# A change to a kernel

A Trainium2 kernel in Tile. Each change is traced through the code before it is run; then its result is given, and at the end why.

## The inputs

The reference program's inputs, by name, type and shape:

~~~text
x: float32 [32, 128, 128]
ctx_1024: float32 [32, 128, 128]
mask_1x1xSxS2_if1: int32 [1, 1, 128, 128]
L0_attn_w_qkv: float32 [384, 128]
L0_attn_w_out: float32 [128, 128]
L0_xattn_Wq: float32 [128, 128]
L0_xattn_bq: float32 [128]
L0_xattn_Wk: float32 [128, 128]
L0_xattn_bk: float32 [128]
L0_xattn_Wv: float32 [128, 128]
L0_xattn_bv: float32 [128]
L0_xattn_Wo: float32 [128, 128]
L0_xattn_bo: float32 [128]
L0_ffn_Wq: float32 [128, 128]
L0_ffn_Wk: float32 [128, 128]
L0_ffn_Wv: float32 [128, 128]
L0_ffn_Wo: float32 [128, 128]
L0_ffn_Wff: float32 [128, 128]
L1_attn_w_qkv: float32 [128, 384]
L1_xattn_Wq: float32 [128, 128]
L1_xattn_bq: float32 [128]
L1_xattn_Wk: float32 [128, 128]
L1_xattn_bk: float32 [128]
L1_xattn_Wv: float32 [128, 128]
L1_xattn_bv: float32 [128]
L1_xattn_Wo: float32 [128, 128]
L1_xattn_bo: float32 [128]
L1_ffn_W_up: float32 [64, 1024]
L1_ffn_A_up: float32 [64, 64, 32]
L1_ffn_B_up: float32 [64, 64, 32]
L1_ffn_scale_up: float32 [1]
L1_ffn_bias_up: float32 [4096]
L1_ffn_W_down: float32 [64, 4096]
L1_ffn_A_down: float32 [64, 32, 64]
L1_ffn_B_down: float32 [64, 32, 64]
L1_ffn_scale_down: float32 [1]
L1_ffn_bias_down: float32 [1024]
L2_attn_w_in: float32 [384, 128]
L2_attn_b_in: float32 [384]
L2_attn_conv_w: float32 [384, 3]
L2_attn_conv_b: float32 [384]
L2_attn_w1: float32 [64, 33]
L2_attn_b1: float32 [64]
L2_attn_w2: float32 [256, 64]
L2_attn_b2: float32 [256]
L2_attn_filt_bias: float32 [2, 128]
L2_attn_filt_decay: float32 [2, 128]
L2_attn_w_out: float32 [128, 128]
L2_attn_b_out: float32 [128]
L2_xattn_W_q: float32 [128, 128]
L2_xattn_b_q: float32 [128]
L2_xattn_W_k: float32 [128, 128]
L2_xattn_b_k: float32 [128]
L2_xattn_W_v: float32 [128, 128]
L2_xattn_b_v: float32 [128]
L2_xattn_W_out: float32 [128, 128]
L2_xattn_b_out: float32 [128]
L2_ffn_W1: float32 [512, 128]
L2_ffn_b1: float32 [512]
L2_ffn_W2: float32 [128, 512]
L2_ffn_b2: float32 [128]
L2_ffn_scale: float32 []
L3_attn_Wq: float32 [128, 1024]
L3_attn_Wk: float32 [128, 1024]
L3_attn_Wv: float32 [128, 1024]
L3_attn_W_pre_th: float32 [16, 16]
L3_attn_W_post_th: float32 [16, 16]
L3_attn_mem_k: float32 [16, 4, 64]
L3_attn_mem_v: float32 [16, 4, 64]
L3_attn_head_scale_params: float32 [1, 16, 1, 1]
L3_attn_Wg: float32 [128, 1024]
L3_attn_bg: float32 [1024]
L3_attn_Wo: float32 [1024, 128]
L3_xattn_wq: float32 [128, 128]
L3_xattn_bq: float32 [128]
L3_xattn_wk: float32 [128, 128]
L3_xattn_bk: float32 [128]
L3_xattn_wv: float32 [128, 128]
L3_xattn_bv: float32 [128]
L3_ffn_Wqkv: float32 [6, 128, 3072]
L3_ffn_q_scale: float32 [6, 64]
L3_ffn_k_scale: float32 [6, 64]
L3_ffn_Wo: float32 [6, 1024, 128]
L3_ffn_ln_g: float32 [6, 128]
L3_ffn_ln_b: float32 [6, 128]
L3_ffn_W1: float32 [6, 128, 682]
L3_ffn_b1: float32 [6, 682]
L3_ffn_W2: float32 [6, 341, 128]
L3_ffn_b2: float32 [6, 128]
~~~

## The kernel

This version passes the check below. Parts that the changes do not touch are left out, as marked.

~~~python
import math
from contextlib import ExitStack
import ml_dtypes
import numpy as np
import concourse.bacc as bacc
import concourse.bass as bass
import concourse.tile as tile
from concourse import mybir
from concourse.bass_utils import run_bass_kernel_spmd
from concourse.masks import make_identity
F32 = mybir.dt.float32
BF16 = mybir.dt.bfloat16
I32 = mybir.dt.int32
U32 = mybir.dt.uint32
# ... lines 15 to 17 left out
PSUM = bass.MemoryType.PSUM
DRAM = bass.MemoryType.DRAM
NB = 32
S = 128
D = 128
EPS = 1e-5
DEPTH = 6
# ... lines 25 to 83 left out
def _rows(i):
    out = {}
    for name, key in (("L0x_bv", "L0_xattn_bv"), ("L0x_bo", "L0_xattn_bo"), ("L1x_bv", "L1_xattn_bv"),
                      ("L1x_bo", "L1_xattn_bo"), ("L2a_bout", "L2_attn_b_out"), ("L2x_bv", "L2_xattn_b_v"),
                      ("L2x_bo", "L2_xattn_b_out"), ("L3x_bv", "L3_xattn_bv")):
        out[name] = np.asarray(i[key])
# ... lines 90 to 92 left out
def _constants():
    p = np.arange(128)
# ... lines 95 to 97 left out
    lin = (np.arange(128) / f(127)).astype(f)
    pe = np.sin((lin[:, None] * np.arange(33, dtype=f)[None, :] * f(10.0)).astype(f)).astype(f).T
    c["pe"] = np.stack([pe[:, ::-1], pe], axis=1)
    c["tw"] = np.broadcast_to(np.stack([lin[::-1], lin])[None], (128, 2, 128))
    small = [
        (p[:, None] % 32 // 8 == np.arange(4)),
        (p[:, None] // 32 == np.arange(4)),
        (p[:, None] // 64 == np.arange(2)),
        (p[:, None] % 32),
        (p[:, None] % 64),
        (p[:, None] // 4 == np.arange(32)),
        (p[:, None] // 2 == np.arange(64)),
        (p[:, None] % 8 == np.arange(8)),
        (p[:, None] == 2 * np.arange(8) + 1),
        (p[:, None] == np.arange(4)),
    ]
    c["small"] = np.concatenate([a.astype(f) for a in small], axis=1)
# ... lines 115 to 120 left out
    ], axis=1).astype(f)
    q, k = p[:, None], p[None, :]
    causal = np.where(k > q, f(-125.0), f(0.0))
    band = np.where((k > q) | (q > k + 32), f(-1.0e30), f(0.0))
    c["half"] = np.concatenate([np.tile(causal, (1, 4)), np.tile(band, (1, 4))], axis=1).astype(bf)
    a, ib, j = (p % 8)[:, None, None], np.arange(16)[None, :, None], np.arange(132)[None, None, :]
    c["mem"] = np.where(8 * ib + a < j - 4, f(FMASK), f(0.0)).reshape(128, 16 * 132)
    hide = np.full((128, 1360), -1.0e30, f)
    for ib in range(16):
        w = 32 * (ib // 4) + 36
        at = (0, 144, 416, 832)[ib // 4] + (ib % 4) * w
        hide[:, at:at + w] = np.where((8 * ib + p % 8)[:, None] < np.arange(w)[None] - 4, f(-1.0e30), f(0.0))
# ... lines 133 to 138 stand in the diff
    t = p.astype(f)
    fr = t[:, None] * inv[None, :]
    fr = np.concatenate([fr, fr], -1)
    base = ((half + f(0.4 * 64)) / f(1.4 * 64)).astype(f)
    power = (t - 64) / f(16)
    sc = np.power(base[None, :], power[:, None]).astype(f)
    sc = np.concatenate([sc, sc], -1)
    sgn = np.where(np.arange(64) < 32, f(-1), f(1))
    cos, sin = np.cos(fr).astype(f), (np.sin(fr) * sgn).astype(f)
    c["rot"] = np.stack([np.stack([cos * sc, sin * sc], 1), np.stack([cos / sc, sin / sc], 1)], 1).astype(f)
# ... lines 149 to 151 left out
for _n, _w in (("m4", 4), ("r4", 4), ("h2", 2), ("j32", 1), ("j64", 1), ("g32", 32), ("t64", 64), ("a8", 8),
# ... lines 153 to 155 left out
BIG = {n: j for j, n in enumerate(("anti", "shift", "bd", "lup", "ldn"))}
def _layout(i):
    mats, cols, rows = _mats(i), _cols(i), _rows(i)
    a = {
        "x": i["x"], "ctx": i["ctx_1024"],
        "mask": np.asarray(i["mask_1x1xSxS2_if1"]).reshape(128, 128),
        "mats": np.stack(list(mats.values()), axis=1),
        "cols": np.stack(list(cols.values()), axis=1),
        "rows": np.stack(list(rows.values()))[None],
    }
    wu = np.asarray(i["L1_ffn_W_up"]).reshape(64, 8, 128).transpose(2, 1, 0)
    a["wup"] = wu
    wd = np.asarray(i["L1_ffn_W_down"]).reshape(64, 64, 64).transpose(1, 2, 0)
    a["wdn"] = np.concatenate([wd, wd], axis=0)
    bu = np.asarray(i["L1_ffn_bias_up"]).reshape(64, 64)
    a["bup"] = np.concatenate([bu, bu], axis=0)
# ... lines 172 to 181 stand in the diff
    z = np.zeros((128, 4), b2.dtype)
    z[:, 0] = b2
    a["lb"] = np.stack([np.asarray(i["L2_ffn_b1"]), z.reshape(512)])
    a["aw"] = np.concatenate([np.asarray(i[f"L3_attn_W{n}"]) for n in "qkvg"], axis=1)
    a["awo"] = np.asarray(i["L3_attn_Wo"]).reshape(8, 128, 128).transpose(1, 0, 2)
    a["abg"] = np.asarray(i["L3_attn_bg"]).reshape(1, 1024)
    pre = np.repeat(np.asarray(i["L3_attn_W_pre_th"]).T, 8, axis=0)
    post = np.repeat(np.asarray(i["L3_attn_W_post_th"]).T, 8, axis=0)
    hs = np.broadcast_to(np.asarray(i["L3_attn_head_scale_params"]).reshape(1, 16), (128, 16))
    a["ath"] = np.concatenate([pre, post, hs], axis=1)
    a["abgT"] = np.asarray(i["L3_attn_bg"]).reshape(8, 128).T
    mv = np.asarray(i["L3_attn_mem_v"]).transpose(1, 0, 2).reshape(4, 1024)
    a["amvr"] = np.tile(np.concatenate([mv, np.zeros_like(mv)]), (16, 1))
    a["amk"] = np.asarray(i["L3_attn_mem_k"]).transpose(1, 0, 2).reshape(4, 1024)
    a["amv"] = np.asarray(i["L3_attn_mem_v"]).transpose(1, 0, 2).reshape(4, 1024)
    a["dqkv"] = i["L3_ffn_Wqkv"]
    a["dwo"] = np.asarray(i["L3_ffn_Wo"]).reshape(DEPTH, 8, 128, 128).transpose(0, 2, 1, 3)
# ... lines 199 to 201 left out
    w2 = np.concatenate([w2, np.asarray(i["L3_ffn_b2"])[:, None], np.zeros((DEPTH, 384 - 342, 128), w2.dtype)], axis=1)
    a["dw2"] = w2.reshape(DEPTH, 3, 128, 128).transpose(0, 2, 1, 3)
    qs = np.stack([np.asarray(i["L3_ffn_q_scale"]), np.asarray(i["L3_ffn_k_scale"])], axis=1)
    a["dqs"] = np.stack([qs, np.concatenate([qs[..., 32:], qs[..., :32]], -1)], axis=2).reshape(1, DEPTH * 256)
    a.update(_constants())
    return {n: np.ascontiguousarray(v) for n, v in a.items()}, list(mats), list(cols), list(rows)
class General:
    def __init__(self, ctx, tc, i, out, names):
# ... lines 210 to 212 left out
        self.mat_at = {n: j for j, n in enumerate(mats)}
        self.col_at = {n: j for j, n in enumerate(cols)}
        self.row_at = {n: j for j, n in enumerate(rows)}
        cp = self.cp = ctx.enter_context(tc.tile_pool(name="const", bufs=1))
        self.X = cp.tile([128, NB, 128], F32, name="X")
        self.load_x()
        def load(key, dt=F32, eng=None):
            src = i[key]
            t = cp.tile(list(src.shape), dt, name=key)
            (eng or nc.scalar).dma_start(out=t, in_=src)
            return t
        self.half = load("c_half", BF16)
        self.small = load("c_small")
        self.cols = load("cols")
        self.rows = load("rows")
        self.big = load("c_big")
        self.ident = cp.tile([128, 128], F32, name="ident")
# ... lines 230 to 237 left out
        self.mv = cp.tile([128, NB, 2], F32, name="mv")
        self.rstd = cp.tile([128, NB], F32, name="rstd")
# ... lines 240 to 243 left out
    def pools(self, es, pre=""):
        self.sp = es.enter_context(self.tc.tile_pool(name=pre + "small", bufs=4))
        self.ps2 = es.enter_context(self.tc.tile_pool(name=pre + "ps2", bufs=2, space=PSUM))
        self.ps1 = es.enter_context(self.tc.tile_pool(name=pre + "ps1", bufs=4, space=PSUM))
    general = True
    def run(self):
        for b in range(NB):
            self.stats(self.X[:, b, :], b)
        with self.tc.tile_pool(name="ctxT", bufs=1) as cx:
# ... lines 253 to 264 left out
    def some_mats(self, cx, lo, hi):
        self.mat_lo = lo
        self.mats = cx.tile([128, hi - lo, 128], F32, name="mats")
        for a, b in ((0, min(8, hi - lo)), (8, hi - lo)):
            if b > a:
                self.nc.scalar.dma_start(out=self.mats[:, a:b, :], in_=self.i["mats"][:, lo + a:lo + b, :])
    def col(self, n):
        j = self.col_at[n]
        return self.cols[:, j:j + 1]
    def row(self, n):
        return self.rows[0:1, self.row_at[n], :]
    def sm(self, n):
        a, b = SMALL[n]
        return self.small[:, a:b]
    def bg(self, n):
        return self.big[:, BIG[n], :]
    def p1(self, shape, name="p1"):
        return self.ps1.tile(shape, F32, tag="p1", name=name)
    def p2(self, shape, name="p2"):
        return self.ps2.tile(shape, F32, tag="p2", name=name)
    def mm(self, out, lhsT, rhs, start=True, stop=True):
        self.nc.tensor.matmul(out, lhsT=lhsT, rhs=rhs, start=start, stop=stop)
    def stats(self, src, b):
        st = self.sp.tile([128, 6], F32, tag="bnst", name="bnst")
        self.nc.vector.bn_stats(st, src)
        self.nc.vector.bn_aggr(self.mv[:, b, :], st)
# ... lines 291 to 294 left out
    def norm4(self, wk, src, b4, name="xn"):
        xn = wk.tile([128, 4, 128], F32, tag=name, name=name)
# ... lines 297 to 301 left out
    def trans4(self, wk, t, name="xnT"):
# ... lines 303 to 311 left out
    def context(self, cx):
        nc = self.nc
        self.ctxT = cx.tile([128, NB * 128], F32, name="ctxT")
        with self.tc.tile_pool(name="ctxin", bufs=2) as wk:
# ... lines 316 to 322 left out
    def mha(self, pre, cross, scale, causal=False, mask=None, out=True):
        nc, tc = self.nc, self.tc
        ob = f"{pre}_bo" in self.row_at
        with ExitStack() as es:
# ... lines 327 to 331 left out
            if mask is not None:
                mi = one.tile([128, 128], I32, name="mi")
                nc.sync.dma_start(out=mi, in_=mask)
                keep = one.tile([128, 128], F32, name="keep")
# ... lines 336 to 428 left out
    def l0_ffn(self):
        nc, tc = self.nc, self.tc
        scale = 128.0 ** -0.5
# ... lines 432 to 519 left out
    def top2(self, wk, logits, kind, G, L, tmask, jmul, jcol, M, n2):
        nc = self.nc
        v8 = wk.tile([128, 8], F32, tag="v8" + kind, name="v8")
        nc.vector.max(v8, logits)
        i8 = wk.tile([128, 8], U32, tag="i8" + kind, name="i8")
        nc.vector.max_index(i8, v8, logits)
        val = wk.tile([128, 2, 2], F32, tag="val" + kind, name="val")
# ... lines 527 to 533 left out
        R = wk.tile([128, 2, G, 2], F32, tag="R" + kind, name="R")
        nc.vector.tensor_tensor(R, val.unsqueeze(2).to_broadcast([128, 2, G, 2]),
                                tmask.unsqueeze(1).unsqueeze(3).to_broadcast([128, 2, G, 2]), ALU.mult)
        pr = self.p1([128, 2, G * 2], "pr")
        self.mm(pr.rearrange("p w g -> p (w g)"), L, R.rearrange("p w g k -> p (w g k)"))
        idx = wk.tile([128, G * 2], U32, tag="idx" + kind, name="idx")
        nc.vector.tensor_scalar(idx, pr[:, 0, :], jmul, jcol, ALU.mult, ALU.add)
        gate = wk.tile([128, G * 2, n2], F32, tag="gate" + kind, name="gate")
# ... lines 542 to 544 left out
    def gather(self, out, table, idx):
        self.nc.gpsimd.indirect_dma_start(
            out=out, out_offset=None, in_=table, in_offset=bass.IndirectOffsetOnAxis(ap=idx, axis=0))
    def l1_ffn(self):
        nc, tc, i = self.nc, self.tc, self.i
        with ExitStack() as es:
            wk = es.enter_context(tc.tile_pool(name="L1f", bufs=2))
            one = es.enter_context(tc.tile_pool(name="L1f1", bufs=1))
            gp = es.enter_context(tc.tile_pool(name="L1fg", bufs=8))
            wup = one.tile([128, 8, 64], F32, name="wup")
            nc.sync.dma_start(out=wup, in_=i["wup"])
            bup = one.tile([128, 64], F32, name="bup")
            nc.sync.dma_start(out=bup, in_=i["bup"])
            bdn = one.tile([128, 128], F32, name="bdn")
            nc.sync.dma_start(out=bdn, in_=i["bdn"])
            wdn = one.tile([128, 64, 64], F32, name="wdn")
            nc.sync.dma_start(out=wdn, in_=i["wdn"])
# ... lines 562 to 564 left out
            for blk in range(4):
                xn8 = wk.tile([128, 8, 128], F32, tag="xn8", name="xn8", bufs=1)
                xT8 = wk.tile([128, 8, 128], F32, tag="xT8", name="xT8", bufs=1)
                for j in range(8):
                    b = 8 * blk + j
                    nc.vector.tensor_scalar(xn8[:, j, :], self.X[:, b, :], self.mv[:, b, 0:1],
                                            self.rstd[:, b:b + 1], ALU.subtract, ALU.mult)
                for q in range(2):
                    p = self.p1([128, 4, 128])
                    for j in range(4):
                        nc.tensor.transpose(p[:, j, :], xn8[:, 4 * q + j, :], self.ident)
                    nc.scalar.copy(xT8[:, 4 * q:4 * q + 4, :], p)
                lp = self.p1([128, 64], "lp")
                xT = xT8.rearrange("d b (n s) -> d (b n) s", s=8)
                for s8 in range(8):
                    self.mm(lp, xT[:, :, s8], wup[:, s8, :], start=s8 == 0, stop=s8 == 7)
                lg = wk.tile([128, 64], F32, tag="lg", name="lg")
                nc.vector.tensor_copy(lg, lp)
                idx, gate = self.top2(wk, lg, "u", 32, self.bg("lup"), self.sm("g32"), 32.0, self.sm("j32"),
                                      self.sm("r4"), 4)
                for j in range(8):
                    hf, t0 = j % 2, 16 * (j // 2)
                    bdx = wk.tile([128, 16, 4, 8], F32, tag="bdx", name="bdx")
                    xr = wk.tile([128, 4, 4, 32], F32, tag="xr", name="xr")
                    nc.gpsimd.tensor_copy(xr, xn8[:, j, :].rearrange("p (d c) -> p d c", d=4).unsqueeze(2)
                                          .to_broadcast([128, 4, 4, 32]))
                    p = self.p1([128, 4, 16, 8])
                    for d4 in range(4):
                        nc.tensor.transpose(p[:, d4].rearrange("p n s -> p (n s)"),
                                            xr[:, d4].rearrange("p r c -> p (r c)"), self.ident)
                    keep = self.bg("bd").rearrange("p (n s) -> p n s", s=8).unsqueeze(1)
                    nc.vector.tensor_tensor(bdx.rearrange("p n d s -> p d n s"), p,
                                            keep.to_broadcast([128, 4, 16, 8]), ALU.mult)
                    gts = []
                    tp = self.p1([128, 4, 2, 64], "tp")
                    for g4 in range(4):
# ... lines 601 to 607 stand in the diff
                    tb = wk.tile([128, 8, 4, 64], F32, tag="tb", name="tb")
                    nc.vector.tensor_tensor(
                        tb, tp.rearrange("p g k c -> p (g k) c").unsqueeze(2).to_broadcast([128, 8, 4, 64]),
                        gate[:, 8 * j:8 * j + 8, :].unsqueeze(3).to_broadcast([128, 8, 4, 64]), ALU.mult)
                    hp = self.p2([128, 16, 64], "hp")
                    for g4 in range(4):
                        o = hp[64 * hf:64 * hf + 64, 4 * g4:4 * g4 + 4, :]
                        for k in range(2):
                            self.mm(o, gts[g4][:, k, 0:64], tb[:, 2 * g4 + k], start=k == 0, stop=k == 1)
                    h = slice(64 * hf, 64 * hf + 64)
                    ht = wk.tile([128, 16, 64], F32, tag="ht", name="ht")
                    nc.vector.scalar_tensor_tensor(ht[h], hp[h], self.col("scale_up")[h],
                                                   bup[h].unsqueeze(1).to_broadcast([64, 16, 64]), ALU.mult, ALU.add)
                    nc.scalar.activation(hbd[h, t0:t0 + 16, hf, :], ht[h], AF.Gelu)
                lp = self.p1([128, 64], "lp")
                hT = hbd.rearrange("p t f c -> p (t f) c")
                for c in range(64):
                    self.mm(lp, hT[:, :, c], wdn[:, c, :], start=c == 0, stop=c == 63)
                lg = wk.tile([128, 64], F32, tag="lg", name="lg")
                nc.vector.tensor_copy(lg, lp)
                idx, gate = self.top2(wk, lg, "d", 64, self.bg("ldn"), self.sm("t64"), 64.0, self.sm("j64"),
                                      self.sm("h2"), 2)
                yT = wk.tile([32, 2, 4, 64, 8], F32, tag="yT", name="yT", bufs=1)
                for t8 in range(8):
                    gts = []
                    tp = self.p1([128, 8, 2, 32], "tp")
                    for u in range(8):
# ... lines 635 to 641 stand in the diff
                    nc.vector.tensor_tensor(
                        tb, tp.rearrange("p g k c -> p (g k) c").unsqueeze(2).to_broadcast([128, 16, 2, 32]),
                        gate[:, 16 * t8:16 * t8 + 16, :].unsqueeze(3).to_broadcast([128, 16, 2, 32]), ALU.mult)
                    yp = self.p1([32, 8, 64], "yp")
                    for u in range(8):
                        for k in range(2):
                            self.mm(yp[:, u, :], gts[u][:, k, 32:64], tb[:, 2 * u + k], start=k == 0, stop=k == 1)
                    yv = yp.rearrange("p t (f d s) -> p f d t s", f=2, d=4)
                    for f in range(2):
                        nc.scalar.copy(yT[:, f, :, 8 * t8:8 * t8 + 8, :], yv[:, f])
                for j in range(8):
                    hf, t0 = j % 2, 16 * (j // 2)
                    b = 8 * blk + j
                    y = self.p1([128, 128], "y")
                    for d4 in range(4):
                        self.mm(y[:, 32 * d4:32 * d4 + 32], yT[:, hf, d4, t0:t0 + 16, :].rearrange("p t s -> p (t s)"),
                                self.ident[0:32, 0:32])
                    t = wk.tile([128, 128], F32, tag="yb", name="yb")
                    nc.vector.scalar_tensor_tensor(t, y, self.col("scale_down"), bdn, ALU.mult, ALU.add)
                    self.addx(b, t)
    def l2_attn(self):
        nc, tc, i = self.nc, self.tc, self.i
        with ExitStack() as es:
            wk = es.enter_context(tc.tile_pool(name="L2a", bufs=2))
            one = es.enter_context(tc.tile_pool(name="L2a1", bufs=1))
            dr = es.enter_context(tc.tile_pool(name="L2ad", bufs=1, space=DRAM))
            flt = dr.tile([2, 128, 256], F32, name="flt")
            with tc.tile_pool(name="L2af", bufs=1) as fp:
# ... lines 670 to 682 left out
                nc.vector.tensor_scalar(arg, ap, self.col("L2a_b1")[0:64], 10.0, ALU.add, ALU.mult)
# ... lines 684 to 695 left out
                for n in range(2):
                    hp = self.p1([128, 128], "hp1")
# ... lines 698 to 712 left out
            for b4 in range(NB // 4):
                xnT = self.trans4(wk, self.norm4(wk, self.X, b4))
                for c in range(3):
# ... lines 716 to 721 left out
                    nc.scalar.activation(cv, pad[:, :, 0:128], AF.Identity, bias=self.col(f"L2a_cb{c}"),
                                         scale=self.col(f"L2a_cw{c}0"))
# ... lines 724 to 726 left out
                    tp = self.p1([128, 4, 128], "tp")
# ... lines 728 to 739 left out
            for n, (src, gate, dst) in enumerate(((V, X0, X0), (X0, X1, X1))):
                for c in range(8):
                    T = tz.tile([128, 16, 128], F32, tag="T", name="T")
# ... lines 743 to 745 left out
                    yp = self.p1([128, 16, 32], "yp")
# ... lines 747 to 758 left out
    def l2_ffn(self):
        nc, tc, i = self.nc, self.tc, self.i
        sc4 = self.col("scale_lora")[0:4]
        with ExitStack() as es:
# ... lines 763 to 777 left out
            for b4 in range(NB // 4):
                xn = self.norm4(wk, self.X, b4)
# ... lines 780 to 788 left out
                tp = self.p1([4, 4, 128], "tp")
# ... lines 790 to 793 left out
                for j in range(4):
                    x = xnT[:, 128 * j:128 * j + 128]
                    hp = self.p1([128, 4, 128], "hp")
# ... lines 797 to 812 left out
    def l3_xattn(self):
        nc, tc = self.nc, self.tc
        scale = 128.0 ** -0.5
# ... lines 816 to 1002 left out
        nc.scalar.activation(th, gp, AF.Tanh, scale=0.5)
# ... lines 1004 to 1026 left out
    def l3_ffn(self):
        nc, tc, i = self.nc, self.tc, self.i
        with ExitStack() as es:
            one = es.enter_context(tc.tile_pool(name="L3f1", bufs=1))
            wt = es.enter_context(tc.tile_pool(name="L3fw", bufs=2))
# ... lines 1032 to 1045 left out
            for l in range(DEPTH):
# ... lines 1047 to 1056 left out
                tab = wt.tile([128, 2, 2, 64], F32, tag="tab", name="tab")
                nc.vector.tensor_tensor(tab.rearrange("p w c d -> p (w c d)"), p, rot, ALU.mult)
                with tc.tile_pool(name=f"L3fa{l}", bufs=2) as wk:
                    self.band_layer(wk, Z, zs2, va2, wqkv, wo, tab)
                with tc.tile_pool(name=f"L3ff{l}", bufs=2) as wk:
# ... lines 1062 to 1144 left out
    def gated_layer(self, wk, Z, l, w1, w2):
# ... lines 1146 to 1158 left out
        for b4 in range(NB // 4):
            xn = wk.tile([128, 4, 128], F32, tag="xn", name="xn")
            for j in range(4):
                b = 4 * b4 + j
                for src, o in ((Z[:, b, 0:64], 0), (H[:, b, :], 64)):
                    nc.vector.tensor_scalar(xn[:, j, o:o + 64], src, self.mv[:, b, 0:1], self.rstd[:, b:b + 1],
                                            ALU.subtract, ALU.mult)
            p = self.p1([128, 512])
            for j in range(4):
                nc.tensor.transpose(p[:, 128 * j:128 * j + 128], xn[:, j, :], self.ident)
            xT = wk.tile([128, 512], F32, tag="xT", name="xT")
            nc.scalar.activation(xT, p, AF.Identity, bias=self.col(f"L3f_b{l}"), scale=self.col(f"L3f_g{l}"))
            us = []
            for c in range(3):
                m = min(128, 341 - 128 * c)
                gp = self.p1([128, 512], "gp")
                self.mm(gp[0:m], w1[:, 341 + 128 * c:341 + 128 * c + m], xT)
                g = wk.tile([128, 512], F32, tag="g", name="g")
                nc.scalar.activation(g[0:m], gp[0:m], AF.Gelu, bias=self.col(f"L3f_b1{l}1{c}")[0:m])
                ap = self.p1([128, 512], "ap")
                self.mm(ap[0:m], w1[:, 128 * c:128 * c + m], xT)
                u = wk.tile([128, 512], F32, tag=f"u{c}", name=f"u{c}")
                nc.vector.scalar_tensor_tensor(u[0:m], ap[0:m], self.col(f"L3f_b1{l}0{c}")[0:m], g[0:m],
                                               ALU.add, ALU.mult)
                us.append((u, m))
# ... lines 1184 to 1193 left out
class Fast(General):
    LOW, HIGH = 1.0e-20, 1.0e25
    general = False
    def __init__(self, *a):
        super().__init__(*a)
        nc, cp = self.nc, self.cp
        self.cert = cp.tile([128, 2, 16], F32, name="cert")
        nc.vector.memset(self.cert, 1.0)
        self.bandT = cp.tile([128, 4, 128], BF16, name="bandT")
        nc.gpsimd.memset(self.bandT, 0.0)
        for sign, base in ((1, 0), (-1, 32)):
            nc.gpsimd.affine_select(out=self.bandT, in_=self.bandT, pattern=[[0, 4], [sign, 128]],
                                    compare_op=ALU.is_ge, fill=-1.0e30, base=base, channel_multiplier=-sign)
# ... lines 1207 to 1226 stand in the diff
        with ExitStack() as es:
# ... lines 1228 to 1234 stand in the diff
            self.l3_ffn()
    def look(self, recip):
        for f, op in enumerate((ALU.min, ALU.max)):
            self.nc.vector.tensor_reduce(self.cert[:, f, self.ncert:self.ncert + 1], recip, AX.XY, op)
        self.ncert += 1
    def verdict(self):
        nc = self.nc
        ext = self.cp.tile([128, 2], F32, name="ext")
        nc.vector.tensor_reduce(ext[:, 0:1], self.cert[:, 0, :], AX.X, ALU.min)
        nc.vector.tensor_reduce(ext[:, 1:2], self.cert[:, 1, :], AX.X, ALU.max)
# ... lines 1245 to 1251 left out
        with self.tc.tile_pool(name="psv", bufs=1, space=PSUM) as ps:
# ... lines 1253 to 1256 left out
    def prepared(self, wk, bank, pre, kind):
        nc = self.nc
        st = {"pre": pre, "kind": kind, "cross": kind in ("cross", "masked"), "out": kind != "plain"}
        if kind in ("causal", "masked"):
            drop = wk.tile([128, 4, 128], BF16, tag="drop", name="drop", bufs=1)
            if kind == "masked":
                mi = wk.tile([128, 128], I32, tag="mi", name="mi", bufs=1)
                nc.sync.dma_start(out=mi, in_=self.i["mask"])
                keep = wk.tile([128, 128], F32, tag="keep", name="keep", bufs=1)
                nc.vector.tensor_scalar(keep, mi, 0, None, ALU.not_equal)
                nc.vector.tensor_scalar(keep, keep, 1.0, 1.0e30, ALU.subtract, ALU.mult)
                p = bank([128, 128], "mp")
                nc.tensor.transpose(p, keep, self.ident)
# ... lines 1270 to 1276 left out
        if st["cross"]:
            st["qb"] = qb = wk.tile([128, 4], F32, tag="qb", name="qb")
            nc.vector.tensor_scalar(qb, self.sm("m4"), self.col(f"{pre}_bq"), None, ALU.mult)
# ... lines 1280 to 1293 left out
    def stream(self, stages, context=False):
        nc, tc = self.nc, self.tc
        M = NB * len(stages)
        with ExitStack() as es:
            wk = es.enter_context(tc.tile_pool(name="st", bufs=2))
            one = es.enter_context(tc.tile_pool(name="st1", bufs=1))
            p2 = es.enter_context(tc.tile_pool(name="stp2", bufs=2, space=PSUM))
            pa = es.enter_context(tc.tile_pool(name="stpa", bufs=2, space=PSUM))
            p1 = es.enter_context(tc.tile_pool(name="stp1", bufs=2, space=PSUM))
            def bank(shape, name):
                return p1.tile(shape, F32, tag="b", name=name)
# ... lines 1305 to 1314 left out
            T, G, E = {}, {}, {}
            def diagonal(t, groups, step):
                return bass.AP(t.tensor, t.offset, [list(t.ap[0]), [4 * step, groups], [step + 8, 4], [1, 8]])
            def normed(g):
                b = slice(4 * (g % 8), 4 * (g % 8) + 4)
                st = T[g // 8]
                v = wk.tile([128, 4], F32, tag="var", name="var")
                nc.vector.tensor_scalar(v, self.mv[:, b, 1], EPS, None, ALU.add)
                rstd = self.rsqrt(wk, v, "n")
                xn = wk.tile([128, 4, 128], F32, tag="xn", name="xn")
# ... lines 1325 to 1335 left out
                    nc.tensor.transpose(p[:, j, :], G[g]["xn"][:, j, :], self.ident)
# ... lines 1337 to 1339 left out
            def projected(g):
                st, s = T[g // 8], G[g]
                pre, cross, xnT = st["pre"], st["cross"], s["xnT"]
# ... lines 1343 to 1375 left out
            def scores(n):
                st, s, j = T[n // NB], G[n // 4], n % 4
                scale = (128.0 if st["kind"] == "keys" else 8.0) ** -0.5
# ... lines 1379 to 1421 left out
            def outputs(n):
# ... lines 1423 to 1426 left out
                tp = bank([128, 2, 2, 2, 2, 4, 8], "tp")
# ... lines 1428 to 1487 left out
            def second(g):
                st, s = T[g // 8], G[g]
                if st["kind"] == "keys":
                    z = unit(s, "z1")
                    p = bank([128, 4, 128], "zp")
                    for j in range(4):
                        nc.tensor.transpose(p[:, j, :], z[:, j, :], self.ident)
                    s["zT"] = wk.tile([128, 4, 128], F32, tag="zT", name="zT")
                    nc.scalar.copy(s["zT"], p)
            def third(g):
                st, s = T[g // 8], G[g]
# ... lines 1499 to 1503 left out
            def last(g):
                st, s = T[g // 8], G[g]
                if st["kind"] == "keys":
                    z = unit(s, "z1")
                    nc.scalar.activation(z, z, AF.Gelu)
# ... lines 1509 to 1511 left out
                del G[g]
            def context_group(g):
                t = wk.tile([128, 4, 128], F32, tag="ct", name="ct")
                nc.sync.dma_start(out=t, in_=self.i["ctx"][4 * g:4 * g + 4].rearrange("b s d -> s b d"))
                p = bank([128, 4, 128], "cp")
                for j in range(4):
                    nc.tensor.transpose(p[:, j, :], t[:, j, :], self.ident)
                nc.scalar.copy(self.ctxT[:, 512 * g:512 * g + 512], p.rearrange("p b s -> p (b s)"))
            for t in range(-4, M + 12):
                for fn, at in ((last, 9), (third, 7), (second, 6), (closed, 5), (features, 4)):
                    n = t - at
                    if n >= 0 and n % 4 == 3 and n < M:
                        fn(n // 4)
                n = t - 2
                if 0 <= n < M and n % 2 == 1:
                    outputs(n)
                if 0 <= t - 1 < M:
                    values(t - 1)
                if 0 <= t < M:
                    scores(t)
                for fn, ahead in ((projected, 1), (turned, 2), (normed, 4)):
                    n = t + ahead
                    if 0 <= n < M and n % 4 == 0:
                        if fn is normed and n % NB == 0:
                            T[n // NB] = self.prepared(wk, bank, *stages[n // NB])
                        fn(n // 4)
                if context and 0 <= t < NB and t % 4 == 2:
                    context_group(t // 4)
    def rsqrt(self, wk, v, name):
        nc, n = self.nc, v.shape[-1]
        y = wk.tile([128, n], F32, tag="ry" + name, name="ry")
        t = wk.tile([128, n], F32, tag="rt" + name, name="rt")
        yi = y.bitcast(I32)
        nc.vector.tensor_scalar(yi, v.bitcast(I32), 1, None, ALU.logical_shift_right)
        nc.vector.tensor_scalar(yi, yi, -1.0, 1597463007.0, ALU.mult, ALU.add)
        for _ in range(3):
            nc.vector.tensor_tensor(t, y, y, ALU.mult)
            nc.vector.scalar_tensor_tensor(t, t, -0.5, v, ALU.mult, ALU.mult)
            nc.vector.scalar_tensor_tensor(y, t, 1.5, y, ALU.add, ALU.mult)
        return y
    def l3_ffn(self):
        if self.general:
            return super().l3_ffn()
        nc, tc, i = self.nc, self.tc, self.i
        N, G = DEPTH * NB, DEPTH * NB // 4
        with ExitStack() as es:
            one = es.enter_context(tc.tile_pool(name="L3f1", bufs=1))
            wt = es.enter_context(tc.tile_pool(name="L3fw", bufs=2))
            wk = es.enter_context(tc.tile_pool(name="L3f", bufs=2))
            p2 = es.enter_context(tc.tile_pool(name="L3fp2", bufs=3, space=PSUM))
            p1 = es.enter_context(tc.tile_pool(name="L3fp1", bufs=2, space=PSUM))
            def bank(shape, name):
                return p1.tile(shape, F32, tag="b", name=name)
            def banks(shape, name):
                return p2.tile(shape, F32, tag="b", name=name)
# ... lines 1567 to 1578 left out
            for b in range(NB):
                nc.vector.tensor_scalar(Z[:, b, :], self.X[:, b, :], self.mv[:, b, 0:1], self.rstd[:, b:b + 1],
                                        ALU.subtract, ALU.mult)
            W, S, F = {}, {}, {}
            def weights(l):
# ... lines 1584 to 1595 left out
                tab = wt.tile([128, 2, 2, 64], F32, tag="tab", name="tab")
# ... lines 1597 to 1606 left out
            def queries(n):
                wqkv, tab = W[n // NB][0], W[n // NB][4]
# ... lines 1609 to 1650 left out
            def scores(n):
# ... lines 1652 to 1654 left out
                for f in range(2):
# ... lines 1656 to 1664 left out
                    nc.scalar.activation(P.rearrange("p h q -> p (h q)"), sc.rearrange("p e c q -> p (e c q)"), AF.Exp,
                                         scale=8.0)
# ... lines 1667 to 1700 left out
            def ff_norm(g):
# ... lines 1702 to 1707 left out
                mv = wk.tile([128, 4, 2], F32, tag="fmv", name="fmv")
# ... lines 1709 to 1714 left out
                rstd = self.rsqrt(wk, v, "f")
                xn = wk.tile([128, 4, 128], F32, tag="xn", name="xn", bufs=1)
# ... lines 1717 to 1724 left out
                    nc.tensor.transpose(p[:, 128 * j:128 * j + 128], F[g]["xn"][:, j, :], self.ident)
                xT = wk.tile([128, 512], F32, tag="xT", name="xT", bufs=1)
# ... lines 1727 to 1779 left out
    def l3_attn(self):
# ... lines 1781 to 1784 left out
        with ExitStack() as es:
# ... lines 1786 to 1839 left out
            X, S = {}, {}
# ... lines 1841 to 1912 left out
            def ranked(n):
# ... lines 1914 to 1917 left out
                for ib in range(7, 14):
# ... lines 1919 to 1921 left out
                    R = ib - 6
# ... lines 1923 to 1957 left out
            def spread(n):
# ... lines 1959 to 1974 left out
                vp = self.p2([128, 1024], "vp")
                for u in range(2):
                    c = slice(512 * u, 512 * u + 512)
# ... lines 1978 to 1980 left out
            def gates(m):
                th = wk.tile([128, 8, 256], F32, tag="th", name="th", bufs=1)
                x = X[m // 2][:, 256 * (m % 2):256 * (m % 2) + 256]
                for c2 in range(4):
                    p = self.p1([128, 2, 256], "gp")
                    for c in range(2):
                        k = 128 * (2 * c2 + c)
                        self.mm(p[:, c, :], aw[:, 3, k:k + 128], x)
                    for c in range(2):
                        nc.scalar.activation(th[:, 2 * c2 + c, :], p[:, c, :], AF.Tanh, scale=0.5,
                                             bias=hb[:, 2 * c2 + c:2 * c2 + c + 1])
                T[m] = th
            def outputs(n):
                s = S.pop(n)
                aT, aM, v = aT2[n % 2], s["aM"], s["v"]
                op = self.p2([128, 8, 128], "op")
# ... lines 1997 to 2008 left out
                self.addx(n, y)
            T = {}
            normed(0)
            for t in range(NB + 5):
                if t % 4 == 3 and t + 1 < NB:
                    normed((t + 1) // 4)
                for fn, lag in ((mixed, 2), (outputs, 5), (spread, 4), (kept, 3), (dots, 1), (queries, 0), (ranked, 2)):
                    n = t - lag
                    if 0 <= n < NB:
                        if fn is spread and n % 2 == 0:
# ... lines 2019 to 2024 stand in the diff
    nc = tc.nc
    k = Fast(ctx, tc, i, out, names)
    k.all()
    bad = k.verdict()
    with tc.If(nc.values_load(bad, min_val=0, max_val=1) > 0):
        k.general = True
        k.load_x()
        General.all(k, "g")
    for g in range(4):
        nc.sync.dma_start(out=out[8 * g:8 * g + 8].rearrange("b s d -> s b d"), in_=k.X[:, 8 * g:8 * g + 8, :])
def kernel(**inputs):
    nc = bacc.Bacc("TRN2", target_bir_lowering=False, num_devices=1)
    arrays, *names = _layout({n: np.asarray(v) for n, v in inputs.items()})
    aps = {n: nc.dram_tensor(f"in_{n}", a.shape, mybir.dt.from_np(a.dtype), kind="ExternalInput").ap()
           for n, a in arrays.items()}
    out = nc.dram_tensor("out_x", (NB, S, D), F32, kind="ExternalOutput").ap()
    with tile.TileContext(nc) as tc, ExitStack() as ctx:
# ... lines 2042 to 2044 left out
~~~

## The check

Each version is built for the chip and then run in the instruction-level simulator with its race detector on. The run must end, and the outputs must be finite and agree with the reference within bounds. A version can fail by a data race, a semaphore race, a deadlock, NaN or inf, wrong values, a read of memory that it has not written, or a refusal by the build. The simulator fills memory that was never written with NaN and refuses most reads of bytes that still belong to an earlier tile. Tile gives a tile its slot at its first write; tiles of one tag take their slots in the order in which the code first writes them, while other ready work may be reordered; a deadlock over slots is found when the kernel is built.

## Change 1, to the kernel above

~~~diff
--- before.py
+++ after.py
@@ -133,6 +133,8 @@
     c["hide"] = hide.astype(bf)
     c["hide2"] = 2 * c["hide"][:, 348:1096].astype(f)
     c["pick"] = np.where(p[:, None] % 8 + 5 == np.arange(16), f(-1), f(0))
+    c["ldn2"] = (p[:, None] // 64 == p[None, :] // 64).astype(f)
+    c["tdn2"] = (p[:, None] % 64 == np.arange(64)).astype(f)
     c["own"] = (p[:, None] // 8 == np.arange(16)).astype(f)
     half = np.arange(0, 64, 2, dtype=f)
     inv = (f(1.0) / np.power(f(10000.0), half / f(64))).astype(f)
@@ -172,10 +174,10 @@
     a["bdn"] = np.tile(np.asarray(i["L1_ffn_bias_down"]).reshape(8, 128), (16, 1))
     au = np.asarray(i["L1_ffn_A_up"]).reshape(64, 64, 8, 4).transpose(0, 3, 2, 1).reshape(64, 32, 64)
     bu = np.asarray(i["L1_ffn_B_up"]).transpose(0, 2, 1)
-    a["tup"] = np.concatenate([au, bu], axis=2).reshape(64 * 32, 128)
+    a["tup"] = np.concatenate([au, bu], axis=2).reshape(64, 32 * 128)
     ad = np.asarray(i["L1_ffn_A_down"]).reshape(64, 8, 4, 64).transpose(0, 3, 2, 1).reshape(64, 64, 32)
     bd = np.asarray(i["L1_ffn_B_down"]).transpose(0, 2, 1)
-    a["tdn"] = np.concatenate([ad, bd], axis=2).reshape(64 * 64, 64)
+    a["tdn"] = np.concatenate([ad, bd], axis=2).reshape(64, 64 * 64)
     a["fw1"] = np.asarray(i["L2_attn_w1"]).T
     a["fw2"] = np.asarray(i["L2_attn_w2"]).T
     b2 = np.asarray(i["L2_ffn_b2"])
@@ -601,7 +603,7 @@
                         g = 4 * j + g4
                         gt = gp.tile([128, 2, 128], F32, tag="gt", name="gt")
                         for k in range(2):
-                            self.gather(gt[:, k, :], i["tup"], idx[:, 2 * g + k:2 * g + k + 1])
+                            self.gather(gt[:, k, :], i["tup"].rearrange("e (i c) -> (e i) c", c=128), idx[:, 2 * g + k:2 * g + k + 1])
                         gts.append(gt)
                         w = bdx[:, 4 * g4:4 * g4 + 4].rearrange("p r d s -> p (r d s)")
                         self.mm(tp[:, g4], w, gt[:, :, 64:128])
@@ -635,7 +637,7 @@
                         t = 8 * t8 + u
                         gt = gp.tile([128, 2, 64], F32, tag="gd", name="gd", bufs=12)
                         for k in range(2):
-                            self.gather(gt[:, k, :], i["tdn"], idx[:, 2 * t + k:2 * t + k + 1])
+                            self.gather(gt[:, k, :], i["tdn"].rearrange("e (i c) -> (e i) c", c=64), idx[:, 2 * t + k:2 * t + k + 1])
                         gts.append(gt)
                         self.mm(tp[:, u], hbd[:, t].rearrange("p f c -> p (f c)"), gt[:, :, 0:32])
                     tb = wk.tile([128, 16, 2, 32], F32, tag="td", name="td")
@@ -1207,20 +1209,26 @@
         self.bandT = self.bandT.rearrange("p c q -> p (c q)")
         self.ncert = 0
     def all(self):
+        m = self.mat_at
+        cuts = (0, m["L2a_in0"], m["L3x_q"], len(m))
         with self.tc.tile_pool(name="ctxT", bufs=1) as cx:
-            self.some_mats(cx, 0, self.mat_at["L3x_q"])
+            self.some_mats(cx, *cuts[0:2])
             self.ctxT = cx.tile([128, NB * 128], F32, name="ctxT")
             with self.tc.tile_pool(name="small0", bufs=4) as self.sp:
                 for b in range(NB):
                     self.stats(self.X[:, b, :], b)
                 self.stream((("L0a", "causal"), ("L0x", "cross"), ("L0f", "keys"), ("L1a", "plain"), ("L1x", "masked")),
                             context=True)
+        with self.tc.tile_pool(name="small3", bufs=4) as self.sp:
+            self.l1_ffn()
+        with self.tc.tile_pool(name="ctxT1", bufs=1) as cx:
+            self.some_mats(cx, *cuts[1:3])
+            self.ctxT = cx.tile([128, NB * 128], F32, name="ctxT")
             with ExitStack() as es:
                 self.pools(es, "a")
-                self.l1_ffn()
                 self.l2_attn()
             with self.tc.tile_pool(name="small1", bufs=4) as self.sp:
-                self.stream((("L2x", "cross"),))
+                self.stream((("L2x", "cross"),), context=True)
             with ExitStack() as es:
                 self.pools(es, "b")
                 self.l2_ffn()
@@ -1228,7 +1236,7 @@
             self.pools(es, "c")
             self.l3_attn()
             with self.tc.tile_pool(name="ctxT2", bufs=1) as cx:
-                self.some_mats(cx, self.mat_at["L3x_q"], len(self.mat_at))
+                self.some_mats(cx, *cuts[2:4])
                 self.context(cx)
                 self.l3_xattn()
         with self.tc.tile_pool(name="small2", bufs=4) as self.sp:
@@ -2019,6 +2027,193 @@
                             gates(n // 2)
                         fn(n)
             self.look(den)
+    def gates(self, wk, p1, logits, n, L, tmask, scale):
+        nc = self.nc
+        v8 = wk.tile([128, 8], F32, tag="v8", name="v8")
+        nc.vector.max(v8, logits)
+        i8 = wk.tile([128, 8], U32, tag="i8", name="i8")
+        nc.vector.max_index(i8, v8, logits)
+        idx = wk.tile([128, 2], U32, tag="idx", name="idx")
+        nc.vector.tensor_scalar(idx, i8[:, 0:2], 63, None, ALU.min)
+        e = wk.tile([128, 2], F32, tag="e", name="e")
+        val = wk.tile([128, 2], F32, tag="val", name="val")
+        nc.vector.tensor_tensor(e[:, 0:1], v8[:, 1:2], v8[:, 0:1], ALU.subtract)
+        nc.scalar.activation(e[:, 0:1], e[:, 0:1], AF.Exp)
+        nc.vector.tensor_scalar(e[:, 1:2], e[:, 0:1], 1.0, None, ALU.add)
+        nc.vector.reciprocal(val[:, 0:1], e[:, 1:2])
+        nc.vector.tensor_tensor(val[:, 1:2], e[:, 0:1], val[:, 0:1], ALU.mult)
+        R = wk.tile([128, n, 2], F32, tag="R", name="R")
+        nc.vector.scalar_tensor_tensor(R, val.unsqueeze(1).to_broadcast([128, n, 2]), scale,
+                                       tmask.unsqueeze(2).to_broadcast([128, n, 2]), ALU.mult, ALU.mult)
+        p = p1.tile([128, n * 2], F32, tag="b", name="pr")
+        self.mm(p, L, R.rearrange("p g k -> p (g k)"))
+        gate = wk.tile([128, n * 2], F32, tag=f"gate{n}", name="gate")
+        nc.vector.tensor_copy(gate, p)
+        return idx, gate
+    def whole(self, wk, out, table, idx):
+        t = wk.tile([128, 4096], F32, tag="whole", name="whole", bufs=2)
+        self.gather(t, table, idx)
+        self.nc.sync.dma_start(out=out, in_=t)
+    def l1_ffn(self):
+        if self.general:
+            return super().l1_ffn()
+        nc, tc, i = self.nc, self.tc, self.i
+        with ExitStack() as es:
+            wk = es.enter_context(tc.tile_pool(name="L1f", bufs=2))
+            one = es.enter_context(tc.tile_pool(name="L1f1", bufs=1))
+            dr = es.enter_context(tc.tile_pool(name="L1fd", bufs=2, space=DRAM))
+            p2 = es.enter_context(tc.tile_pool(name="L1fp2", bufs=3, space=PSUM))
+            p1 = es.enter_context(tc.tile_pool(name="L1fp1", bufs=2, space=PSUM))
+            def bank(shape, name):
+                return p1.tile(shape, F32, tag="b", name=name)
+            def banks(shape, name):
+                return p2.tile(shape, F32, tag="b", name=name)
+            def load(key, shape):
+                t = one.tile(shape, F32, name=key)
+                nc.sync.dma_start(out=t, in_=i[key])
+                return t
+            wup, bup, bdn = load("wup", [128, 8, 64]), load("bup", [128, 64]), load("bdn", [128, 128])
+            wdn, ldn, tdn = load("wdn", [128, 64, 64]), load("c_ldn2", [128, 128]), load("c_tdn2", [128, 64])
+            A, B, C = {}, {}, {}
+            def routed(k):
+                b8 = slice(8 * k, 8 * k + 8)
+                v = wk.tile([128, 8], F32, tag="var", name="var")
+                nc.vector.tensor_scalar(v, self.mv[:, b8, 1], EPS, None, ALU.add)
+                rstd = self.rsqrt(wk, v, "n")
+                xn = wk.tile([128, 8, 128], F32, tag="xn8", name="xn8")
+                for j in range(8):
+                    nc.vector.tensor_scalar(xn[:, j, :], self.X[:, 8 * k + j, :], self.mv[:, 8 * k + j, 0:1],
+                                            rstd[:, j:j + 1], ALU.subtract, ALU.mult)
+                nc.gpsimd.tensor_tensor(self.X[:, b8, :], self.X[:, b8, :], bdn.unsqueeze(1).to_broadcast([128, 8, 128]),
+                                        ALU.add)
+                xT = wk.tile([128, 8, 128], F32, tag="xT8", name="xT8", bufs=1)
+                for q in range(2):
+                    p = bank([128, 4, 128], "xp")
+                    for j in range(4):
+                        nc.tensor.transpose(p[:, j, :], xn[:, 4 * q + j, :], self.ident)
+                    nc.scalar.copy(xT[:, 4 * q:4 * q + 4, :], p)
+                lp = bank([128, 64], "lp")
+                x = xT.rearrange("d b (n s) -> d (b n) s", s=8)
+                for s in range(8):
+                    self.mm(lp, x[:, :, s], wup[:, s, :], start=s == 0, stop=s == 7)
+                lg = wk.tile([128, 64], F32, tag="lg", name="lg")
+                nc.vector.tensor_copy(lg, lp)
+                idx, gate = self.gates(wk, p1, lg, 32, self.bg("lup"), self.sm("g32"), self.col("scale_up"))
+                tab = dr.tile([2, 128, 4096], F32, tag="tup", name="tup")
+                for c in range(2):
+                    self.whole(wk, tab[c], i["tup"], idx[:, c:c + 1])
+                A[k] = (xn, gate, tab)
+            def first(k):
+                xn, gate, tab = A.pop(k)
+                h = wk.tile([128, 64, 64], F32, tag="h", name="h")
+                for m in range(4):
+                    hp = [banks([128, 2, 512], "hp") for _ in range(2)]
+                    G, TB = [], []
+                    for f in range(2):
+                        j = 2 * m + f
+                        gt = wk.tile([128, 4, 2, 128], F32, tag="gt", name="gt", bufs=4)
+                        for c in range(2):
+                            nc.sync.dma_start(out=gt[:, :, c, :],
+                                              in_=tab[c, 16 * j:16 * j + 16].rearrange("(g r) (i c) -> (r i) g c", g=4,
+                                                                                       c=128))
+                        xr = wk.tile([128, 4, 4, 32], F32, tag="xr", name="xr")
+                        nc.gpsimd.tensor_copy(xr, xn[:, j, :].rearrange("p (d c) -> p d c", d=4).unsqueeze(2)
+                                              .to_broadcast([128, 4, 4, 32]))
+                        p = bank([128, 4, 16, 8], "bx")
+                        for d in range(4):
+                            nc.tensor.transpose(p[:, d].rearrange("p n s -> p (n s)"),
+                                                xr[:, d].rearrange("p r c -> p (r c)"), self.ident)
+                        bdx = wk.tile([128, 16, 4, 8], F32, tag="bdx", name="bdx")
+                        keep = self.bg("bd").rearrange("p (n s) -> p n s", s=8).unsqueeze(1)
+                        nc.vector.tensor_tensor(bdx.rearrange("p n d s -> p d n s"), p,
+                                                keep.to_broadcast([128, 4, 16, 8]), ALU.mult)
+                        tp = bank([128, 4, 2, 64], "tp")
+                        for g in range(4):
+                            w = bdx[:, 4 * g:4 * g + 4].rearrange("p r d s -> p (r d s)")
+                            self.mm(tp[:, g], w, gt[:, g, :, 64:128])
+                        tb = wk.tile([128, 8, 64], F32, tag="tb", name="tb", bufs=3)
+                        nc.vector.tensor_tensor(tb, tp.rearrange("p g k c -> p (g k) c"),
+                                                gate[:, 8 * j:8 * j + 8].unsqueeze(2).to_broadcast([128, 8, 64]),
+                                                ALU.mult)
+                        G.append(gt)
+                        TB.append(tb)
+                    for g in range(4):
+                        for c in range(2):
+                            for r in range(4):
+                                for f in range(2):
+                                    o = hp[r // 2][64 * f:64 * f + 64, r % 2, 64 * g:64 * g + 64]
+                                    q = slice(32 * r, 32 * r + 32)
+                                    self.mm(o, G[f][q, g, c, 0:64], TB[f][q, 2 * g + c, :], start=c == 0, stop=c == 1)
+                    ht = wk.tile([128, 4, 4, 64], F32, tag="ht", name="ht")
+                    for u in range(2):
+                        nc.vector.tensor_tensor(ht[:, :, 2 * u:2 * u + 2, :].rearrange("p g r c -> p r g c"),
+                                                hp[u][:, :, 0:256].rearrange("p r (g c) -> p r g c", g=4),
+                                                bup.unsqueeze(1).unsqueeze(1).to_broadcast([128, 2, 4, 64]), ALU.add)
+                    nc.scalar.activation(h[:, 16 * m:16 * m + 16, :], ht.rearrange("p g r c -> p (g r) c"), AF.Gelu)
+                B[k] = h
+            def rerouted(k):
+                h = B[k]
+                lp = banks([128, 2, 512], "lp2")
+                for c in range(64):
+                    for f in range(2):
+                        q = slice(64 * f, 64 * f + 64)
+                        self.mm(lp[q, f, 0:64], h[q, :, c], wdn[q, c, :], start=c == 0, stop=c == 63)
+                lg = wk.tile([128, 64], F32, tag="lg", name="lg")
+                for f in range(2):
+                    nc.vector.tensor_copy(lg[64 * f:64 * f + 64], lp[64 * f:64 * f + 64, f, 0:64])
+                idx, gate = self.gates(wk, p1, lg, 64, ldn, tdn, 1.0)
+                tab = dr.tile([2, 128, 4096], F32, tag="tdn", name="tdn")
+                for c in range(2):
+                    self.whole(wk, tab[c], i["tdn"], idx[:, c:c + 1])
+                C[k] = (gate, tab)
+            def second(k):
+                h = B.pop(k)
+                gate, tab = C.pop(k)
+                for m in range(4):
+                    yT = wk.tile([32, 2, 4, 16, 8], F32, tag="yT", name="yT", bufs=1)
+                    for w in range(2):
+                        t0 = 16 * m + 8 * w
+                        gd = wk.tile([128, 8, 2, 64], F32, tag="gd", name="gd", bufs=4)
+                        for c in range(2):
+                            for f in range(2):
+                                src = tab[c, 64 * f + t0:64 * f + t0 + 8]
+                                nc.sync.dma_start(out=gd[64 * f:64 * f + 64, :, c, :],
+                                                  in_=src.rearrange("u (o c) -> o u c", c=64))
+                        tp = banks([128, 2, 512], "td")
+                        for u in range(8):
+                            for f in range(2):
+                                q = slice(64 * f, 64 * f + 64)
+                                self.mm(tp[q, f, 64 * u:64 * u + 64], h[q, t0 + u, :], gd[q, u, :, 0:32])
+                        tb = wk.tile([128, 16, 32], F32, tag="tdb", name="tdb")
+                        for f in range(2):
+                            q = slice(64 * f, 64 * f + 64)
+                            nc.vector.tensor_tensor(tb[q], tp[q, f].rearrange("p (u c) -> p u c", c=32),
+                                                    gate[q, 2 * t0:2 * t0 + 16].unsqueeze(2).to_broadcast([64, 16, 32]),
+                                                    ALU.mult)
+                        yp = banks([128, 2, 512], "yp")
+                        for u in range(8):
+                            for c in range(2):
+                                for f in range(2):
+                                    q = slice(64 * f, 64 * f + 64)
+                                    self.mm(yp[0:32, f, 32 * u:32 * u + 32], gd[q, u, c, 32:64], tb[q, 2 * u + c, :],
+                                            start=c == 0, stop=c == 1)
+                        for f in range(2):
+                            nc.scalar.copy(yT[:, f, :, 8 * w:8 * w + 8, :],
+                                           yp[0:32, f, 0:256].rearrange("p (t d s) -> p d t s", d=4, s=8))
+                    y = bank([128, 2, 128], "y")
+                    for f in range(2):
+                        for d in range(4):
+                            self.mm(y[:, f, 32 * d:32 * d + 32], yT[:, f, d].rearrange("p t s -> p (t s)"),
+                                    self.ident[0:32, 0:32])
+                    b = 8 * k + 2 * m
+                    x = self.X[:, b:b + 2, :]
+                    nc.vector.scalar_tensor_tensor(x, y, self.col("scale_down"), x, ALU.mult, ALU.add)
+                    for f in range(2):
+                        self.stats(self.X[:, b + f, :], b + f)
+            for fn, k in ((routed, 0), (routed, 1), (first, 0), (rerouted, 0), (routed, 2), (first, 1), (rerouted, 1),
+                          (second, 0), (routed, 3), (first, 2), (rerouted, 2), (second, 1), (first, 3), (rerouted, 3),
+                          (second, 2), (second, 3)):
+                fn(k)
 STAGES = ("l0_attn", "l0_xattn", "l0_ffn", "l1_attn", "l1_xattn", "l1_ffn", "l2_attn", "l2_xattn", "l2_ffn",
           "l3_attn", "l3_xattn")
 def tile_decoder(ctx, tc, i, out, names):
~~~

### Trace

1. The diff, hunk by hunk.
- `_constants` gains `ldn2` [128,128] and `tdn2` [128,64].
- `_layout` reshapes `tup` to [64,4096] and `tdn` to [64,4096].
- The two gathers of the general `l1_ffn` view them as 2048x128 and 4096x64 rows.
- `all` cuts the matrices into three ranges, closes the first `ctxT` pool after the five-stage stream, runs `l1_ffn` alone, opens pool `ctxT1` with a fresh `self.ctxT`, and calls `self.stream((("L2x", "cross"),), context=True)`.
- `some_mats` for L3 takes `cuts[2:4]`.
- New methods are `gates`, `whole` and a fast `l1_ffn`, with pools `L1f`, `L1f1`, `L1fd` (DRAM), `L1fp2` (3 slots of 2 banks) and `L1fp1` (2 slots of 1 bank).

2. Do the new constants reach the kernel under the names used? `load("c_ldn2", ...)` and `load("c_tdn2", ...)` follow the form of `load("c_half", BF16)`. The prefixing line is left out. The shapes agree: [128,128] and [128,64].

3. Are the tables the same bytes? `tup` was (64*32, 128) and `tdn` was (64*64, 64). The rearranges `"e (i c) -> (e i) c"` with c=128 and c=64 rebuild exactly those rows, so the general path is unchanged.

4. `gates`. `i8[:, 0:2]` is clamped to 63, so the gather stays inside 64 rows. R[p,g,k] = val * scale * mask. For n=64, `ldn2` sums over one 64-row half and `tdn2` picks p%64==t, so gate[p',2t+k] is the value of row 64*(p'//64)+t. The output is 128 fp32 columns, inside one bank. `second` reads `gate[q, 2 * t0:2 * t0 + 16]`, which matches. For n=32 the read is `8 * j:8 * j + 8`, and j=7 ends at 64, the width of the tile.

5. `whole` and the reads back. Gather, then a sync store to `tab[c]`, then loads in `first`. A DMA reading what another wrote needs a semaphore wait, and Tile tracks the DRAM tile `tab`. In `first`, j=0 takes rows 0:16 and j=7 takes rows 112:128. In `"(g r) (i c) -> (r i) g c"`, r steps 4096 and i steps 128 with 32 values, 32*128=4096, so `(r i)` is one uniform dim of 128. The destination `gt[:, :, c, :]` is [128,4,128] with partitions in dim 0. In `second` the source is [64,8,64], and for m=3, w=1, f=1 the rows are 120:128. All in bounds.

6. PSUM of `first`. Pools take 3*2+2*1=8 banks, and no other PSUM pool is open at that call. In `hp[r // 2][64 * f:64 * f + 64, r % 2, ...]`, the row tile 32r goes to its own bank: r=0,1 use the two of hp[0], r=2,3 the two of hp[1]. The PSUM page of the Trainium skill says that unsynchronized writes of different row tiles of one tiling mode into one bank × quadrant collide; here each r has its own bank. Does a start clear an open sum? For g=0, c=0 opens (r,f) and c=1 closes it before g=1 starts; f=0 and f=1 are in different quadrants. Bits are cleared, not data, so finished columns survive.

7. PSUM of `rerouted` and `second`. `lp[q, f, 0:64]` keeps bank f and quadrants 64f apart for each of the two interleaved sums over c. `tp[q, f, ...]` is single-shot, filling columns 0 to 511 at u=7. `yp[0:32, f, 32u...]` has row tile f in bank f, and each u closes before u+1 in that bank. No clearing of an open sum.

8. Slots. At m=0 `hp` takes two of three slots; at m=1 the first takes the third and the second waits for m=0's `ht` additions, which depend on nothing later. `gt` bufs=4 with two per trip and `tb` bufs=3 with two per trip also drain. `A`, `B`, `C` hold at most two entries: routed 0, routed 1, then first 0 before routed 2; h of 0 and 1 live until second 0, before first 2. `tdn` tabs 0 and 1 likewise. No cycle shows.

9. Space in the fast `l1_ffn`. `whole` 32 KiB, `h` 32, `gt` 16, `gd` 16, `xn8` 8, `ht` 8, `tb` 6, four each for `xT8`, `xr`, `bdx`, `yT`, `tdb`, small tiles about 3, weights about 20: near 161 KiB. The printed const tiles add roughly 25 to 30 KiB. That total stays well under 208 KiB, and the mats and `ctxT` are closed by then.

10. Who writes `self.ctxT` for L2x? Before the change the tile filled in the first stream stayed alive, and the call was `self.stream((("L2x", "cross"),))`. Now it is a new tile in `ctxT1`; `l2_attn` sits between and has no printed line that writes it. The only writer is `context_group(g)`, through `self.ctxT[:, 512 * g:512 * g + 512]`, run under `if context and 0 <= t < NB and t % 4 == 2`. Group 0 is written at t=2, group 1 at t=6, group 7 at t=30.

11. When does the cross stage read it? With one stage, M=32 and T[0] is the cross stage. `(projected, 1)` runs group g at t=4g-1: group 0 at t=-1, group 1 at t=3, group 7 at t=27. `scores(4g)` runs at t=4g, `values(4g)` at t=4g+1. All three precede t=4g+2. In the first stream this is harmless: stage 0 is causal and the first cross item is n=32, projected at t=31, after t=30 wrote the last group.

12. Could the reader be later than t=4g+2? The key and value sources are in left-out lines 1343 to 1375, and the body of `values` is left out too. `projected` unpacks `pre, cross, xnT = st["pre"], st["cross"], s["xnT"]`, which is how a choice between own input and context would be made. Even a reader in `scores` or `values` comes too early. Only `outputs` (n=1 at t=3) follows, and keys must exist before the scores. So for every group the code issues the read before the write.

13. Can Tile's reordering repair it? It takes dependencies from code order; a later write of the same bytes becomes write-after-read. The first reads of columns 0:512 therefore find a tile with no writer, and no printed line fills it earlier.

14. Weighing. The new `l1_ffn` traces clean in banks, indices and slots. The moved context load is the fault: L2x projects `ctxT` columns three steps before `context_group` writes them, on every schedule. It should be met as a read of memory never written; NaN onward would be the same fault seen later. The doubt is in the left-out reader lines.

Verdict before the run: it reads memory that it has not written, or goes out of bounds (chance of passing: 8 in 100).

### Result

The version read memory that it had not written, or went out of bounds.

~~~text
RuntimeError: Attempt to read data for sbuf tensor ctxT_13510 (id: 1290) accessed memory that's potentially conflicting with
  - xn8_10600 (line 2083, 
~~~

## Trying a fix

Steps 10 to 13 found this fault. `ctxT_13510` is the tile read; `xn8_10600` and line 2083 belong to the closed `l1_ffn`, whose bytes it reuses. The message is cut after line 2083. The new tile needs each of its eight groups before L2x projects that group; `context` supplies them.

~~~diff
--- before.py
+++ after.py
@@ -1224,10 +1224,10 @@
         with self.tc.tile_pool(name="ctxT1", bufs=1) as cx:
             self.some_mats(cx, *cuts[1:3])
-            self.ctxT = cx.tile([128, NB * 128], F32, name="ctxT")
             with ExitStack() as es:
                 self.pools(es, "a")
+                self.context(cx)
                 self.l2_attn()
             with self.tc.tile_pool(name="small1", bufs=4) as self.sp:
-                self.stream((("L2x", "cross"),), context=True)
+                self.stream((("L2x", "cross"),))
             with ExitStack() as es:
                 self.pools(es, "b")
~~~

`context` makes `ctxT` in `cx` and likely fills every column through `p1`, as the L3 call does under pools `c`, so the L2x projection finds a written tile. The pair of mats and `ctxT` sat beside `l2_attn` before the change too, with more mats. `ctxin` closes before `l2_attn`. The remaining risk is a second fault that this one hid, in the new `l1_ffn` or in the statistics it leaves for `l2_attn`. Chance of passing: 82 in 100.

The patched version passed the check.

The run confirms that filling `ctxT` before the L2x stream removes the refused read, since the same reads now follow the writes, and that no second fault stops the check; the patched version was not run on a chip. The patch cures the fault. It gives up issuing the context groups inside the L2x stream. `self.context(cx)` could also stand after `self.l2_attn()` under pools `a`, untested. That `context` fills every column through `p1` was a guess at left-out lines.

## Why change 1 failed

The deciding rule, that a read must follow its write in code order, comes from the code's order and the message. What protected these lines before the change was the first stream: stage 0 is causal, the first cross group is projected at t=31, after the last context group at t=30, and L2x reused the tile already filled. By that order a chip would project leftover bytes as context, so it would be harmed (not run).

The trace in hindsight. The forecast was right, by the real cause. Steps 10 and 11 decided it: one writer at t=4g+2, projection at t=4g-1; both recount correctly.

Step 12 is false in "Only `outputs` (n=1 at t=3) follows": `features` first runs at t=7, with `closed`, `second`, `third` and `last` later, and `scores(3)` runs at t=3 too. The conclusion does not depend on it.

Steps 12 to 14 rested on the left-out reader lines. The message settles that `ctxT` is read too early, and the pass of the patched version confirms that filling the tile before the stream is enough; it does not show which line reads first. Step 2's left-out naming is borne out by that pass, which agrees with the slot, bank and space counts of steps 6 to 9, though it does not check each number.

To carry over. When a software-pipelined stream that loads a shared input is reused with a different stage list, recompute the trip of each load against the trip of its first reader; a lead supplied by an earlier stage may be gone.
